# A change to a kernel

A Trainium2 kernel in Tile. Each change is traced through the code before it is run; then its result is given, and at the end why.

## The inputs

The reference program's inputs, by name, type and shape:

~~~text
L0_attn_x: float32 [16, 512, 128]
L0_attn_wave_w: float32 [16, 128]
L0_attn_wave_b: float32 [16]
L0_attn_kernel_w: float32 [512, 128]
L0_attn_kernel_b: float32 [512]
L0_attn_out_w: float32 [128, 128]
L0_ffn_w12: float32 [8, 512, 128]
L0_ffn_w3: float32 [8, 128, 256]
L0_ffn_gate_w: float32 [8, 128]
L0_c: float32 [16, 128]
L0_wmod: float32 [128, 768]
~~~

## The kernel

This version passes the check below. Parts that the changes do not touch are left out, as marked.

~~~python
from contextlib import ExitStack
import concourse.bass as bass
import concourse.tile as tile
from concourse import mybir
from concourse.masks import make_identity
from concourse._compat import with_exitstack
from concourse.ap import dram_disjoint_views
FP = mybir.dt.float32
BF = mybir.dt.bfloat16
F16 = mybir.dt.float16
I16 = mybir.dt.int16
I32 = mybir.dt.int32
U8 = mybir.dt.uint8
AF = mybir.ActivationFunctionType
ALU = mybir.AluOpType
AX = mybir.AxisListType
PSUM = bass.MemoryType.PSUM
B, L, C = 16, 512, 128
H, K = 8, 64
E, FF = 8, 256
P = 128
NT = L // P
BW = 8
NA = L // BW
NE = K + 1
NCOL = L + 2 * NE
FAR = 1.0e5
TIE = 2.0 ** -19
GRID = 32.0
LN_EPS = 1e-5
MIN_FREQ, MAX_FREQ = 1.0, 16.0
D = C // H
NQ = H // 2
GB = 4
NG = B // GB
NP = GB // 2
GR = GB * BW
PADB = 5
# ... lines 39 to 45 stand in the diff
@with_exitstack
def adaln_kernel(
    ctx: ExitStack,
    tc: tile.TileContext,
    x: bass.AP,
    wave_wT: bass.AP,
    wave_b: bass.AP,
    kernel_wT: bass.AP,
    kernel_b: bass.AP,
    out_wT: bass.AP,
    w12T: bass.AP,
    w3T: bass.AP,
    gate_wT: bass.AP,
    cT: bass.AP,
    wmod: bass.AP,
    pos: bass.AP,
    lower: bass.AP,
    out: bass.AP,
):
    nc = tc.nc
    V, S, G, T = nc.vector, nc.scalar, nc.gpsimd, nc.tensor
    def pool(name, bufs, **kw):
        return ctx.enter_context(tc.tile_pool(name=name, bufs=bufs, **kw))
    const = pool("const", 1)
    dram = pool("dram", 1, space=bass.MemoryType.DRAM)
    ps_v = pool("ps_v", 2, space=PSUM)
    ps_y = pool("ps_y", 1, space=PSUM)
    ps_m = pool("ps_m", 3, space=PSUM)
    big = pool("big", 1)
    attn_scope = ExitStack()
    work = attn_scope.enter_context(tc.tile_pool(name="work", bufs=2))
    setup_scope = ExitStack()
    setup = setup_scope.enter_context(tc.tile_pool(name="setup", bufs=1))
    def vtile(name):
        return ps_v.tile([P, 2, L], FP, tag="v", name=name)
    def mtile(name):
        return ps_m.tile([P, L], FP, tag="m", name=name)
    def load(name, src, shape, eng=None):
        t = const.tile(shape, FP, name=name)
        (eng or nc.sync).dma_start(t, src)
        return t
    xrows = x.rearrange("b (a r) d -> (b a) (r d)", r=BW)
    def load_x(p):
        t = work.tile([P, BW, C], FP, tag="xin", name="xin")
        nc.sync.dma_start(t, xrows[p * P : (p + 1) * P].rearrange("p (r d) -> p r d", r=BW))
        return t
    c_sb = load("c_sb", cT, [P, B])
    xins = [load_x(0), load_x(1)]
    wm_sb = setup.tile([P, 6 * C], FP, tag="wm", name="wm_sb")
# ... lines 95 to 97 left out
    ident = const.tile([P, P], FP, name="ident")
    make_identity(nc, ident)
    sc = const.tile([P, B], FP, name="sc")
    S.activation(sc, c_sb, AF.Sigmoid)
    V.tensor_tensor(sc, sc, c_sb, ALU.mult)
    gpt = vtile("gpt")
    gp = gpt.rearrange("p n t -> p (n t)")[0:B]
    T.matmul(gp[:, 0 : 4 * C], sc, wm_sb[:, 0 : 4 * C], start=True, stop=True)
    T.matmul(gp[:, 4 * C : 6 * C], sc, wm_sb[:, 4 * C : 6 * C], start=True, stop=True)
    modr = setup.tile([B, 6, C], FP, tag="modr", name="modr")
    S.copy(modr.rearrange("b m c -> b (m c)"), gp[:, 0 : 6 * C])
    mod_d = dram.tile([B, 6, C], FP, name="mod_d")
    gsg = setup.tile([B, C], FP, tag="gsg", name="gsg")
    V.tensor_scalar(modr[:, 1:5:3, :], modr[:, 1:5:3, :], 1.0, None, ALU.add)
    nc.sync.dma_start(mod_d[:, 0:2], modr[:, 0:2])
    for m in (2, 5):
# ... lines 114 to 116 left out
        S.activation(g, g, AF.Abs)
# ... lines 118 to 120 left out
    def rstd(rs, var, src):
        t = src.tile(list(rs.shape), FP, tag="t", name="t")
        ve = src.tile(list(rs.shape), FP, tag="ve", name="ve")
        ri, ti, vi = rs.bitcast(I32), t.bitcast(I32), ve.bitcast(I32)
        return [
            lambda: V.tensor_scalar(ve, var, LN_EPS, None, ALU.add),
            lambda: V.tensor_scalar(ti, vi, 1, None, ALU.arith_shift_right),
            lambda: V.tensor_scalar(ri, ti, -1.0, float(0x5F3759DF), ALU.mult, ALU.add),
# ... lines 129 to 140 left out
    def later(fn):
        if paced:
            late.append(fn)
# ... lines 144 to 149 left out
    class Group:
        def __init__(self, g):
            self.g, self.rws, self.zcs, self.turned = g, {}, {}, 0
        def begin(self):
            self.hT = big.tile([P, GB, NA, BW], FP, tag="hT", name="hT", bufs=2)
# ... lines 155 to 157 left out
            for p in range(NP):
                bc = work.tile([P, 2, C], FP, tag="bc1", name="bc")
                for n in range(2):
                    b = self.g * GB + 2 * p + n
                    nc.sync.dma_start(
                        bc[n * NA : (n + 1) * NA],
                        mod_d[b : b + 1, 0:2, :].to_broadcast([NA, 2, C]),
                    )
                self.bc.append(bc)
# ... lines 167 to 178 left out
        def scale(self, p, h):
            for r in (2 * h, 2 * h + 1):
                S.activation(
# ... lines 182 to 184 left out
        def modulate(self, p, h, k, eng=G):
            u = self.u[p][:, h * BW // 2 : (h + 1) * BW // 2]
            eng.tensor_tensor(
                u, u, self.bc[p][:, 1 - k : 2 - k, :].to_broadcast([P, BW // 2, C]),
                (ALU.mult, ALU.add)[k],
            )
        def store(self, p):
            u = self.u[p]
            z_d = zds[self.g, p] = dram.tile([2, NQ, L + BW, 2 * D], FP, name=f"z_d{self.g}_{p}")
            for n in range(2):
                ps = slice(n * NA, (n + 1) * NA)
# ... lines 196 to 203 left out
        def turn(self, p, h):
            hr = BW // 2
            tp = mtile("htp").rearrange("p (r b a) -> p r b a", r=hr, b=2)
            for k in range(hr):
                T.transpose(
                    tp[:, k].rearrange("p b a -> p (b a)"), self.u[p][:, h * hr + k, :], ident
                )
            later(lambda: self.turned_by(tp, p, h))
        def turned_by(self, tp, p, h):
            hr = BW // 2
            for n in range(2):
                S.copy(
                    self.hT[:, 2 * p + n, :, h * hr : (h + 1) * hr],
# ... lines 217 to 219 left out
        def pieces(self, eng=G):
# ... lines 221 to 237 left out
            out += [Work(lambda p=p, h=h: self.turn(p, h), pe=0.7, act=1.3, lag=1) for p, h in two]
            out += [Work(lambda p=p: self.store(p)) for p in range(NP)]
            return out
        def waves(self):
            wt = mtile("wt")
            for b in range(GB):
                T.matmul(
                    wt[32 * b : 32 * b + 32], wv_sb[:, b % 2, :],
                    self.hT[:, b].rearrange("p c r -> p (c r)"), start=True, stop=True,
                    skip_group_check=True,
                )
            self.wr = work.tile([P, L], FP, tag="ev", name="wr", bufs=3)
            later(lambda: S.activation(self.wr, wt, AF.Identity, bias=wvb_sb))
        def gates(self):
            tp = mtile("wtp").rearrange("p (i t) -> p i t", i=NT)
            for i in range(NT):
                T.transpose(tp[:, i, :], self.wr[:, i * P : (i + 1) * P], ident)
# ... lines 255 to 259 left out
            later(lambda: S.activation(self.tokens(self.f), tv[:, :, :, 0:H], AF.Sigmoid))
            later(lambda: S.activation(self.tokens(self.vl), tv[:, :, :, H : 2 * H], AF.Tanh))
# ... lines 262 to 283 left out
        def center(self, k):
            rfp, vcp = self.parts(R_RF, 4), self.parts(R_C, 4)
            if k == 0:
                rel = crel.unsqueeze(1).unsqueeze(3).to_broadcast([P, GB, NT, H])
# ... lines 288 to 293 left out
            if k == 1:
                rel = crel.unsqueeze(1).unsqueeze(3).to_broadcast([P, GB, NT, H])
# ... lines 296 to 307 left out
        def rows(self, b):
            tp = mtile("rtp").bitcast(BF)[:, 0:L].rearrange("p (i t) -> p i t", i=NT)
            for i in range(NT):
                T.transpose(tp[:, i, :], prm[:, b * NT + i].rearrange("p q r -> p (q r)"), idb)
            rw = self.rws[b] = work.tile([P, L], BF, tag="rw", name="rw", bufs=2 * GB)
            later(lambda: S.copy(rw, tp.rearrange("p i t -> p (i t)")))
        def ends(self, b, k):
            if k == 0:
                za = self.za = work.tile([P, 2, 2, 32], FP, tag="za", name="za")
                for s, (c, r) in enumerate(((0, 0), (NA - 1, BW - 1))):
                    V.tensor_scalar(za[:, s], hm[:, s], self.hT[:, b, c, r : r + 1], None, ALU.mult)
                zc = self.zcs[b] = work.tile([P, 2, P], FP, tag="zc", name="zc", bufs=2 * GB)
                G.memset(zc, 0.0)
                return
            zp, zc = mtile("zp")[:, 0:P], self.zcs[b]
            T.transpose(zp, self.za.rearrange("p s n k -> p (s n k)"), ident)
            for s in range(2):
                ps = slice(64 * s, 64 * s + 64)
                later(lambda ps=ps, s=s: S.copy(zc[ps, s, :], zp[ps]))
# ... lines 327 to 346 left out
    def kernel_values(gr, q, k):
        kd_ = kds[q % 2]
        kp = mtile("kp")
        T.matmul(
            kp, kw[:, q].rearrange("p k n -> p (k n)"),
            gr.hT[:, :, 16 * k : 16 * k + 16].rearrange("p b c r -> p c b r"), start=True, stop=True,
        )
        later(lambda: kernel_rows(kp, q, k))
    def kernel_rows(kp, q, k):
        kd_ = kds[q % 2]
        ev = work.tile([P, L], FP, tag="ev", name="ev", bufs=3)
        S.activation(ev, kp, AF.Identity, bias=kbc[:, q : q + 1])
        cols = slice(1 + 16 * k, 17 + 16 * k)
        nc.sync.dma_start(kd_[2 * PADB : KROWS - 2 * PADB, cols].rearrange("p c t -> p (c t)"), ev)
        for o, p0 in ((0, 0), (KROWS - 2 * PADB, P - 2)):
            nc.sync.dma_start(
                kd_[o : o + 2 * PADB, cols].rearrange("(k n) c t -> n k (c t)", n=2),
                ev[p0 : p0 + 2].unsqueeze(1).to_broadcast([2, PADB, L]),
            )
    def load_kernel(q, k):
# ... lines 367 to 370 left out
        row = 2 * (PADB + K // 2 + a0 - s1)
        src = bass.AP(
            kd_.tensor, kd_.offset + row * KW + s1 * GR,
# ... lines 374 to 379 left out
    kw = const.tile([P, NQ, K, 2], FP, name="kw")
    S.copy(
        kw.rearrange("p q k n -> p q n k"), kwr.rearrange("p (q n) k -> p q n k", n=2)
    )
    kbc = const.tile([P, NQ], FP, name="kbc")
# ... lines 385 to 388 left out
    zero = const.tile([P, 193], FP, name="zero")
    G.memset(zero, 0.0)
# ... lines 391 to 394 left out
    for kt in kts:
        G.memset(kt, 0.0)
# ... lines 397 to 406 left out
    idb = const.tile([P, P], BF, name="idb")
    V.tensor_copy(idb, ident)
    negn = const.tile([P, P], BF, name="negn")
    V.tensor_scalar(negn, ident, -SUB, None, ALU.mult)
    ones = const.tile([P, P], FP, name="ones")
    G.memset(ones, 1.0)
    wv_sb = const.tile([P, 2, 32], FP, name="wv_sb")
    wvb_sb = const.tile([P, 1], FP, name="wvb_sb")
    G.memset(wv_sb, 0.0)
    G.memset(wvb_sb, 0.0)
# ... lines 417 to 425 left out
    toki = const.tile([P, NT], I32, name="toki")
    G.iota(toki, pattern=[[P, NT]], base=0, channel_multiplier=1)
    tok = const.tile([P, NT], FP, name="tok")
    V.tensor_copy(tok, toki)
    crel = const.tile([P, NT], FP, name="crel")
    V.tensor_scalar(crel, tok, -1.0, float(L // 2), ALU.mult, ALU.add)
    gt_sb = load("gt_sb", gate_wT, [P, E])
    lower_sb = load("lower_sb", lower, [P, E * E])
    ow = const.tile([P, 2, C], FP, name="ow")
# ... lines 435 to 439 left out
    kd = const.tile([P, NQ, 2, 2, K // 2], FP, name="kd")
# ... lines 441 to 447 left out
    bd = const.tile([P, NQ], FP, name="bd")
    bnx = const.tile([P, NQ], FP, name="bnx")
    G.memset(bnx, 0.0)
# ... lines 451 to 460 left out
    par = const.tile([P, 1], FP, name="par")
# ... lines 462 to 464 left out
    npar = const.tile([P, 1], FP, name="npar")
    V.tensor_scalar(npar, par, -1.0, 1.0, ALU.mult, ALU.add)
    hsel = const.tile([P, 2, 2 * D], FP, name="hsel")
# ... lines 468 to 478 left out
    G.iota(pi, pattern=[[0, 1]], base=0, channel_multiplier=1)
# ... lines 480 to 482 left out
    for o in range(0, P, 32):
        V.tensor_scalar(s8[o : o + 32], pf[o : o + 32], float(-o), 8.0, ALU.add, ALU.mult)
# ... lines 485 to 488 left out
    for r in range(NV):
        V.tensor_scalar(jt[:, r : r + 1], a8, float(r - L // 2), None, ALU.add)
    t1 = setup.tile([P, NV + 3, NR], FP, tag="t5", name="t1")
    G.memset(t1, 0.0)
    for n in range(2):
        V.tensor_scalar(
            t1[:, 0:NV, R_RF + n : R_L : 4], jt.unsqueeze(2).to_broadcast([P, NV, 3]),
            odd[:, n : n + 1], None, ALU.mult,
        )
        V.tensor_copy(
            t1[:, 0:NV, R_C + n : R_L : 4],
            odd[:, n : n + 1].unsqueeze(2).to_broadcast([P, NV, 3]),
        )
    for k, val in enumerate((GRID, -GRID, -TIE)):
# ... lines 503 to 506 left out
    sg = setup.tile([P, 1], FP, tag="t7", name="sg")
    V.tensor_scalar(sg, msk, -1.0, 1.0, ALU.mult, ALU.add)
    V.tensor_scalar(sg[64:P], sg[64:P], -1.0, None, ALU.mult)
    ed = setup.tile([P, 1], FP, tag="t8", name="ed")
    V.tensor_scalar(ed[0:64], s8[0:64], 248.0, None, ALU.subtract)
    V.tensor_copy(ed[64:P], s8[64:P])
    V.tensor_tensor(ed, ed, sg, ALU.mult)
    for qd in range(4):
        ps, n, right = slice(32 * qd, 32 * qd + 32), qd % 2, qd >= 2
        V.tensor_copy(t1[ps, I_E, R_RF + n : R_L : 4], ed[ps].to_broadcast([32, 3]))
        V.tensor_copy(t1[ps, I_E, R_L + n : R_ONE : 2], sg[ps].to_broadcast([32, 3]))
        V.memset(t1[ps, I_0, R_RF + n : R_L : 4], -float(L // 2))
        V.memset(t1[ps, I_0, R_C + n : R_L : 4], -1.0 if right else 1.0)
        vals = (-GRID, GRID + 32.0, TIE) if right else (GRID, -GRID, -TIE)
        for k, val in enumerate(vals):
            V.memset(t1[ps, I_E : I_0 + 1, R_ONE + k : R_ONE + k + 1], val)
    nm = setup.tile([P, 1], FP, tag="t9", name="nm")
    V.tensor_scalar(nm, msk, -1.0, 1.0, ALU.mult, ALU.add)
    V.tensor_scalar(t1[:, I_E, R_ONE : R_ONE + 3], t1[:, I_E, R_ONE : R_ONE + 3], nm, None, ALU.mult)
    V.tensor_scalar(msk, msk, 64.0, None, ALU.mult)
    V.tensor_tensor(t1[:, I_E, R_ONE : R_ONE + 1], t1[:, I_E, R_ONE : R_ONE + 1], msk, ALU.add)
    V.memset(t1[0:64, I_F, R_ONE : R_ONE + 1], 1.0)
    for n, m in ((0, npar), (1, par)):
        fr = t1[64:P, I_F, R_F + n : R_F + 6 : 2]
        V.tensor_scalar(fr, ones[64:P, 0:3], m[64:P], -1.0, ALU.mult, ALU.mult)
    t4 = setup.tile([P, NV + 3, NQ, NR], BF, tag="t10", name="t4")
    V.tensor_copy(t4, t1.unsqueeze(2).to_broadcast([P, NV + 3, NQ, NR]))
    vt = const.tile([P, NV + 3, P], BF, name="vt")
    for o in range(0, NV + 3, 4):
        tp = mtile("tp").bitcast(BF)[:, 0 : 4 * P].rearrange("p (i t) -> p i t", i=4)
        for i in range(4):
            T.transpose(tp[:, i, :], t4[:, o + i].rearrange("p q r -> p (q r)"), idb)
        S.copy(vt[:, o : o + 4, :], tp)
    hm = const.tile([P, 2, 2, 32], FP, name="hm")
    for n, m in ((0, npar), (1, par)):
        for s in range(2):
            V.tensor_scalar(hm[:, s, n, :], ones[:, 0:32], m, None, ALU.mult)
    prm = const.tile([P, GB * NT, NQ, NR], BF, name="prm")
    G.memset(prm, 0.0)
    V.memset(prm[:, :, :, R_ONE : R_ONE + 3], 1.0)
    for f in first.taps():
        f.fn()
    for k in range(4):
        kernel_values(first, 1, k)
    setup_scope.close()
    cell = attn_scope.enter_context(tc.tile_pool(name="cell", bufs=2))
    lo_t = dram.tile([E * REG, 2 + C], FP, name="lo_d")
# ... lines 554 to 567 stand in the diff
        return [lambda e=e: piece(e) for e in range(E)]
    tri = const.tile([P, P], BF, name="tri")
    G.memset(tri, 1.0)
    G.affine_select(tri, tri, pattern=[[1, P]], compare_op=ALU.is_gt, fill=0.0, base=0, channel_multiplier=-1)
    oneb = const.tile([P, P], BF, name="oneb")
    G.memset(oneb, 1.0)
    regi = const.tile([P, 2, E], I32, name="regi")
    G.iota(regi, pattern=[[0, 2], [REG, E]], base=0, channel_multiplier=0)
    reg0 = const.tile([P, 2, E], FP, name="reg0")
    V.tensor_copy(reg0, regi)
    run = const.tile([P, 2, E], FP, name="run")
    V.tensor_copy(run, reg0)
    def counting(name, n, step, base):
        t = const.tile([P, n], I32, name=name + "i")
        G.iota(t, pattern=[[step, n]], base=base, channel_multiplier=0)
        f = const.tile([P, n], FP, name=name)
        V.tensor_copy(f, t)
        return f
    xm5 = counting("xm5", E, 1, 2 - (E - 1))
# ... lines 587 to 593 stand in the diff
        zi = cell.tile([P, BW + 1, 2 * D], FP, tag="zi", name="zi", bufs=4)
        src = zds[g, b // 2][b % 2, q]
        for n in range(2):
            zn = zi[n:P:2]
            nc.sync.dma_start(zn[:, 0:BW, :], src[0:L].rearrange("(a r) d -> a r d", r=BW))
            nc.sync.dma_start(
                zn[:, BW : BW + 1, :],
                src[BW : L + BW].rearrange("(a r) d -> a r d", r=BW)[:, 0:1, :],
            )
        return zi
    def mask_z(zi):
        dz = cell.tile([P, BW, 2 * D], FP, tag="dz", name="dz", bufs=4)
        return [
            lambda: G.tensor_tensor(zi, zi, hsel[:, 0:1, :].to_broadcast([P, BW + 1, 2 * D]), ALU.mult),
            lambda: G.tensor_tensor(dz, zi[:, 1 : BW + 1], zi[:, 0:BW], ALU.subtract),
        ], (zi[:, 1 : BW + 1], dz)
    ENDS = ((0, 0), (1, NA - CL))
    class Cells:
        def __init__(self, gr, q, p):
            self.gr, self.q, self.p = gr, q, p
            self.clip = [None, None]
        def load(self):
            self.zi = [load_z(self.gr.g, self.q, 2 * self.p + n) for n in range(2)]
        def mask(self, k):
            if k == 0:
                made = [mask_z(zi) for zi in self.zi]
                self.zt = [m[1] for m in made]
                self.masks = [f for m in made for f in m[0]]
            self.masks[k]()
        def begin(self):
            self.rw = [self.gr.rws[2 * self.p + n] for n in range(2)]
            self.prev, self.ready = None, []
        def row_group(self, n):
            o = 32 * ((self.q + 2 * n) % NQ)
            return slice(o, o + 32)
        def values(self, j):
            v = self.v = vtile("v")
            for n in range(2):
                g = self.row_group(n)
                T.matmul(v[:, n, :], vt[g, j, :], self.rw[n][g], start=True, stop=True)
            self.new = None
            if j < BW:
                n8 = cell.tile([P, 2, L], U8, tag="n8", name="n8", bufs=3)
                S.activation(n8, v, AF.Relu)
                self.new = cell.tile([P, 2, L], I16, tag="nk", name="nk", bufs=3)
                G.tensor_scalar(self.new, n8, 64.0, 64.0, ALU.mult, ALU.add)
        def kernel(self, j):
            kt = kts[self.q % 2]
            if j == 0:
                self.kc = cell.tile([P, 2, L], FP, tag="kc", name="kc", bufs=1)
# ... lines 644 to 647 left out
            src = bass.AP(
# ... lines 649 to 651 left out
            S.copy(self.kc.rearrange("p n (c r) -> p n c r", r=BW)[:, :, :, r0 : r0 + nr], src)
        def subtract(self, j):
            prev, self.prev = self.prev, self.new
            if j:
                for n in range(2):
                    T.matmul(
                        self.v[:, n, :], negn, prev[:, n, :].bitcast(F16), start=False, stop=True,
                        skip_group_check=True,
                    )
        def taps(self, j):
# ... lines 662 to 664 left out
            w = cell.tile([P, 2, L], FP, tag="w", name="w")
            V.scalar_tensor_tensor(w, v, -0.5, self.kc, ALU.is_gt, ALU.mult)
            xx = cell.tile([P, 2, L], FP, tag="xx", name="xx")
            V.scalar_tensor_tensor(xx, v, TIE + 0.5, w, ALU.add, ALU.mult)
            self.ready.append((r, w, xx))
        def contract(self):
            r, w, xx = self.ready.pop(0)
            if r == 0:
                self.y = ps_y.tile([P, L], FP, tag="y", name="y")
            for k, m in ((1, xx), (0, w)):
                for n in range(2):
                    o = 64 * k + 32 * n
                    T.matmul(
                        self.y[o : o + 32], self.zt[n][k][:, r, :], m[:, n, :], start=(r == 0),
                        stop=(r == BW - 1), skip_group_check=True,
                    )
        def clip_count(self, n):
# ... lines 682 to 684 left out
            for t, i in ((ce, I_E), (ck, I_0)):
                for s, c0 in ENDS:
                    ps = slice(64 * s, 64 * s + 64)
                    T.matmul(
# ... lines 689 to 691 left out
            for s, c0 in ENDS:
                T.matmul(
                    kc[64 * s : 64 * s + 64], kd[:, q, s].rearrange("p n k -> p (n k)"),
                    self.gr.hT[:, b, c0 : c0 + CL].rearrange("p c r -> p (c r)"), start=True, stop=True,
                )
            later(lambda: self.clip_out(n, ce, ck, kc))
        def clip_out(self, n, ce, ck, kc):
            q, N = self.q, CL * BW
            cn = cell.tile([P, 2, N], I32, tag="cn", name="cn")
            S.activation(cn[:, 0], ce, AF.Relu)
            S.activation(cn[:, 1], ck, AF.Relu)
            kb = cell.tile([P, N], FP, tag="kb", name="kb", bufs=1)
            S.activation(kb, kc, AF.Identity, bias=bd[:, q : q + 1])
            self.clip[n] = (cn, kb)
        def clip_weight(self, n):
            cn, kb = self.clip[n]
            ct = cell.tile([P, CL * BW], FP, tag="ct", name="ct", bufs=1)
            V.scalar_tensor_tensor(ct, cn[:, 0], 32.0, cn[:, 1], ALU.min, ALU.min)
            wc = cell.tile([P, CL * BW], FP, tag="wc", name="wc")
            V.tensor_tensor(wc, kb, ct, ALU.mult)
            self.clip[n] = wc
        def clip_add(self):
            for s, c0 in ENDS:
                for n in range(2):
                    zc = self.gr.zcs[2 * self.p + n]
                    T.matmul(
                        self.y[32 * n : 32 * n + 32, BW * c0 : BW * (c0 + CL)],
                        zc[:, s, self.q * 2 * D : (self.q + 1) * 2 * D],
                        self.clip[n], start=False, stop=False, skip_group_check=True,
                    )
        def take(self):
            ys = self.ys = cell.tile([P, L], FP, tag="ys", name="ys", bufs=1)
            S.copy(ys, self.y)
        def finish(self, eng=G):
            fp = mtile("fp")
            for n in range(2):
                g = self.row_group(n)
                for o in (32 * n, 64 + 32 * n):
                    T.matmul(
                        fp[o : o + 32], vt[g, I_F, o : o + 32], self.rw[n][g], start=True, stop=True,
                        skip_group_check=True,
                    )
            later(lambda: self.times(fp, eng))
        def times(self, fp, eng):
            fs = cell.tile([P, L], FP, tag="fs", name="fs", bufs=1)
            S.copy(fs, fp)
            yg = self.yg = cell.tile([P, L], FP, tag="yg", name="yg", bufs=2)
            eng.tensor_tensor(yg, self.ys, fs, ALU.mult)
        def keep(self):
            self.y_d = dram.tile([P, L], FP, name=f"y_d{self.gr.g}_{self.q}_{self.p}")
            nc.sync.dma_start(self.y_d, self.yg)
    P_LO, S_HI, H2, X1, GB2, P_HI, TOK = 0, 1, 2, 2 + C, 2 + 2 * C, 2 + 3 * C, 3 + 3 * C
    WROW = 4 + 3 * C
    class Dispatch:
        def __init__(self, gr, cs):
            self.cs = cs
            self.b0 = gr.g * GB + 2 * cs[0].p
            self.po = [None, None]
        def begin(self):
            self.w = [work.tile([P, NT, WROW], FP, tag="wrow", name="wrow", bufs=4) for _ in range(2)]
            self.gb = work.tile([P, 2, C], FP, tag="gb", name="gb", bufs=1)
            self.yl, self.xt = [], []
            for n in range(2):
                b = self.b0 + n
                t = work.tile([P, NT, C], FP, tag="xt", name="xt", bufs=2)
                nc.sync.dma_start(t, x[b].rearrange("(i p) d -> p i d", p=P))
                self.xt.append(t)
                nc.sync.dma_start(self.gb[:, n, :], mod_d[b : b + 1, 2, :].to_broadcast([P, C]))
                nc.sync.dma_start(
                    self.w[n][:, :, GB2:P_HI], mod_d[b : b + 1, 5:6, :].to_broadcast([P, NT, C])
                )
                self.yl.append([cell.tile([P, L], FP, tag="yl", name="yl", bufs=4) for _ in range(2)])
                for q in range(NQ - 1):
                    self.rows_of(n, q, self.cs[q].y_d)
        def rows_of(self, n, q, src):
            for k in range(2):
                o, i = 64 * (q % 2) + 32 * k, 64 * k + 32 * n
                nc.sync.dma_start(self.yl[n][q // 2][o : o + 32], src[i : i + 32])
        def load_last(self):
            for n in range(2):
                self.rows_of(n, NQ - 1, self.cs[-1].yg)
# ... lines 773 to 776 left out
        def load_shift(self):
            self.bc = []
            for m in range(2):
                b = self.b0 + m
                bc = work.tile([P, 2, C], FP, tag="bc", name="bc2")
                nc.sync.dma_start(bc, mod_d[b : b + 1, 3:5, :].to_broadcast([P, 2, C]))
                self.bc.append(bc)
        def multiply(self, n, k):
            po = mtile("po")[:, 0 : 2 * C].rearrange("p (i d) -> p i d", i=2)
            for i in range(2):
                for h in range(2):
                    o = (2 * k + i) * P
                    T.matmul(
                        po[:, i], self.yl[n][h][:, o : o + P], ow[:, h, :],
                        start=(h == 0), stop=(h == 1), skip_group_check=True,
                    )
            x1 = self.w[n][:, 2 * k : 2 * k + 2, X1:GB2]
            later(
                lambda: V.tensor_tensor(
                    x1, po, self.gb[:, n : n + 1, :].to_broadcast([P, 2, C]), ALU.mult
                )
            )
        def add(self, n, eng=G):
# ... lines 800 to 815 left out
        def scale(self, n, both=False):
            w = self.w[n]
            for i in range(NT):
# ... lines 819 to 825 left out
                S.activation(
# ... lines 827 to 829 left out
        def modulate(self, n, k, eng=G):
            h2, bc = self.w[n][:, :, H2:X1], self.bc[n]
            eng.tensor_tensor(
                h2, h2, bc[:, 1 - k : 2 - k, :].to_broadcast([P, NT, C]), (ALU.mult, ALU.add)[k]
            )
        def transpose(self, n):
            if n == 0:
                self.hT = work.tile([P, 2, L], FP, tag="h2T", name="h2T", bufs=1)
            tp = mtile("ntp").rearrange("p (i t) -> p i t", i=NT)
            for i in range(NT):
                T.transpose(tp[:, i, :], self.w[n][:, i, H2:X1], ident)
            later(lambda: S.copy(self.hT[:, n, :], tp.rearrange("p i t -> p (i t)")))
        def scores(self):
            sp = mtile("sp")[:, 0 : 2 * NT * E].rearrange("p (i e) -> p i e", e=E)
            for k in range(2 * NT):
                n, i = divmod(k, NT)
                T.matmul(
                    sp[:, k, :], self.hT[:, n, i * P : (i + 1) * P], gt_sb, start=True, stop=True
                )
            self.s = work.tile([P, 2 * NT, E], FP, tag="s", name="s", bufs=1)
            later(lambda: S.copy(self.s, sp))
        def ranks(self, k):
# ... lines 852 to 854 left out
            if k == 0:
                ge = cell.tile([P, n2 * E * E], FP, tag="ge", name="ge", bufs=1)
                ge = self.ge = ge.rearrange("p (i e f) -> p i e f", i=n2, e=E)
                V.tensor_tensor(
                    ge, s.unsqueeze(2).to_broadcast(full), s.unsqueeze(3).to_broadcast(full), ALU.is_ge
                )
            elif k == 1:
                low = lower_sb.rearrange("p (e f) -> p e f", e=E).unsqueeze(1).to_broadcast(full)
                V.tensor_tensor(self.ge, self.ge, low, ALU.mult)
            elif k == 2:
                row = self.row = work.tile([P, n2, E], FP, tag="row", name="rowsum", bufs=1)
                V.tensor_reduce(row, self.ge, AX.X, ALU.add)
# ... lines 867 to 869 left out
        def pick(self):
            n2, row, col = 2 * NT, self.row, self.col
            full = [P, n2, E]
            V.tensor_tensor(row, row, col, ALU.subtract)
            top = self.top = work.tile(full, FP, tag="top", name="top", bufs=1)
            V.tensor_tensor(top, row, xm5.unsqueeze(1).to_broadcast(full), ALU.is_lt)
            V.tensor_tensor(col, top, k8.unsqueeze(1).to_broadcast(full), ALU.mult)
# ... lines 877 to 881 left out
        def shares(self):
# ... lines 883 to 886 left out
            V.tensor_tensor(ms, oh, self.s.unsqueeze(2).to_broadcast([P, n2, 2, E]), ALU.mult)
# ... lines 888 to 891 left out
            for n in range(2):
                df, w = self.df[:, n * NT : (n + 1) * NT], self.w[n]
                S.activation(w[:, :, P_LO : P_LO + 1], df, AF.Sigmoid)
                S.activation(w[:, :, P_HI : P_HI + 1], df, AF.Sigmoid, scale=-1.0)
        def count(self):
            ob, k2 = self.ob, 2 * E
            rk = mtile("rk")
            for n in range(2):
                o = n * (NT + 1) * k2
                for i in range(NT):
                    for k in range(i + 1):
                        T.matmul(
                            rk[:, o + i * k2 : o + i * k2 + k2], tri if k == i else oneb,
                            ob[:, n * NT + k, :], start=(k == 0), stop=(k == i),
                            skip_group_check=True,
                        )
                for k in range(NT):
                    T.matmul(
                        rk[:, o + NT * k2 : o + NT * k2 + k2], oneb, ob[:, n * NT + k, :],
                        start=(k == 0), stop=(k == NT - 1), skip_group_check=True,
# ... lines 912 to 914 left out
            later(lambda: S.copy(self.rk, rk[:, 0:m]))
        def places(self, k):
            k2 = 2 * E
            sl, rf = self.ms, run.rearrange("p s e -> p (s e)")
            if k < 2:
                o = k * (NT + 1) * k2
                V.tensor_tensor(
                    sl[:, k * NT : (k + 1) * NT].rearrange("p i s e -> p i (s e)"),
                    self.rk[:, o : o + NT * k2].rearrange("p (i k) -> p i k", k=k2),
                    rf.unsqueeze(1).to_broadcast([P, NT, k2]), ALU.add,
                )
                V.tensor_tensor(rf, rf, self.rk[:, o + NT * k2 : o + NT * k2 + k2], ALU.add)
            elif k == 2:
                V.tensor_tensor(sl, sl, self.oh, ALU.mult)
                pl = self.pl = work.tile([P, 2 * NT, 2], FP, tag="pl", name="pl", bufs=1)
                V.tensor_reduce(pl, sl, AX.X, ALU.add)
                self.at = big.tile([P, 2, 2 * NT], I32, tag="at", name="at", bufs=2)
                V.tensor_copy(self.at.rearrange("p s i -> p i s"), pl)
            else:
                for n in range(2):
                    w = self.w[n]
                    V.tensor_scalar(
                        w[:, :, S_HI : S_HI + 1], self.pl[:, n * NT : (n + 1) * NT, 1:2],
                        -float(SKIP), None, ALU.add,
                    )
                    V.tensor_scalar(
                        w[:, :, TOK : TOK + 1], tok.unsqueeze(2), 1.0,
                        float((self.b0 + n) * L - SKIP), ALU.mult, ALU.add,
                    )
        def put(self, k, s):
            name, o, m = (("lo", P_LO, 2 + C), ("hi", H2, 3 * C + 2))[s]
            n, i = divmod(k, NT)
            G.indirect_dma_start(
                views[name][self.b0 * NT + k],
                bass.IndirectOffsetOnAxis(ap=self.at[:, s, k : k + 1], axis=0),
                self.w[n][:, i, o : o + m], None,
            )
        def make(self, last=False):
            e = V if last else G
# ... lines 954 to 956 left out
            out = [
                Work(lambda n=n, k=k: self.multiply(n, k), 6 * int(n == k == 0), pe=0.8, dve=0.4)
                for n in range(2) for k in range(2)
            ]
            out += [Work(lambda: self.add(0, e), 1, pool=1.1), Work(lambda: self.add(1, e), pool=1.1)]
            out += [
                Work(lambda n=n, h=h: self.moments(n, h), int(n == h == 0), dve=0.9)
                for n in range(2) for h in range(2)
            ]
            out += [Work(lambda: root.extend(self.root()))]
            out += [Work(lambda: [root.pop(0)() for _ in range(4)], dve=0.9) for _ in range(3)]
            out += [Work(self.shift, dve=0.2)]
            out += two(lambda n: self.scale(n, last), 1, act=1.2)
            for k in range(2):
                out += two(lambda n, k=k: self.modulate(n, k, e), 1 - k, pool=1.1)
            return out
        def sort(self):
            out = [Work(lambda n=n: self.transpose(n), 1 - n, pe=0.7, act=0.6) for n in range(2)]
            out += [Work(self.scores, 1, pe=1.0, act=0.2)]
            out += [
                Work(lambda k=k: self.ranks(k), int(k == 0), dve=(0.7, 0.7, 0.7, 1.0)[k]) for k in range(4)
            ]
            out += [Work(self.pick, dve=1.1), Work(self.shares, dve=1.0, act=0.8)]
            out += [Work(self.count, 1, pe=1.2, act=0.3)]
            out += [
                Work(lambda k=k: self.places(k), int(k == 0), dve=(0.5, 0.5, 0.9, 0.8)[k]) for k in range(4)
            ]
            return out
        def puts(self):
            return [
                Work(lambda k=k, s=s: self.put(k, s), int(k == s == 0), pool=1.3)
                for s in range(2) for k in range(2 * NT)
            ]
    wx = {}
    def load_w12():
        t = kts[0].rearrange("p s n t -> p (s n t)")
        wx[0] = t[:, 0 : E * 2 * FF].rearrange("p (e f) -> p e f", e=E)
        nc.sync.dma_start(wx[0], w12T)
    def load_w3():
        t = big.tile([P, GB, NA, BW], FP, tag="hT", name="w3_sb", bufs=2)
        wx[1] = t.rearrange("p b c r -> p (b c r)").rearrange("p (e f) -> p e f", e=E)
        nc.sync.dma_start(wx[1], w3T.rearrange("p e n c -> p e (n c)"))
    tab = const.tile([P, 2, 2, NTL], I32, name="tab")
    sk = const.tile([P, 2, NTL], FP, name="sk")
    def tile_table():
        def small(name, shape, dt=FP):
# ... lines 1003 to 1009 stand in the diff
            ) if n > 64 else t
        cnt = small("cnt", [P, 2, E])
# ... lines 1012 to 1018 stand in the diff
        low = lower_sb.rearrange("p (e f) -> p e f", e=E).unsqueeze(1).to_broadcast([P, 2, E, E])
        V.tensor_tensor(sq, tl.unsqueeze(2).to_broadcast([P, 2, E, E]), low, ALU.mult)
        upto = small("upto", [P, 2, E])
        V.tensor_reduce(upto, sq, AX.X, ALU.add)
        V.tensor_tensor(upto, upto, tl, ALU.add)
        dc = small("dc", [P, 2, E - 1])
        V.tensor_tensor(dc, cnt[:, :, 1:E], cnt[:, :, 0 : E - 1], ALU.subtract)
        full = [P, 2, NTL, E - 1]
        past = small("past", full)
        V.tensor_tensor(
            past, upto[:, :, 0 : E - 1].unsqueeze(2).to_broadcast(full),
            kf.unsqueeze(1).unsqueeze(3).to_broadcast(full), ALU.is_le,
        )
        ef = small("ef", [P, 2, NTL])
        V.tensor_reduce(ef, past, AX.X, ALU.add)
        pm = small("pm", full)
        V.tensor_tensor(pm, past, tl[:, :, 0 : E - 1].unsqueeze(2).to_broadcast(full), ALU.mult)
        V.tensor_reduce(sk, pm, AX.X, ALU.add)
        V.tensor_tensor(sk, kf.unsqueeze(1).to_broadcast([P, 2, NTL]), sk, ALU.subtract)
        V.tensor_scalar(sk, sk, float(MT), None, ALU.mult)
        V.tensor_tensor(pm, past, dc.unsqueeze(2).to_broadcast(full), ALU.mult)
        bs = small("bs", [P, 2, NTL])
        V.tensor_reduce(bs, pm, AX.X, ALU.add)
        V.tensor_tensor(bs, bs, cnt[:, :, 0:1].to_broadcast([P, 2, NTL]), ALU.add)
        V.tensor_scalar(bs, bs, -float(MT), 0.0, ALU.add, ALU.max)
        V.tensor_tensor(bs, bs, sk, ALU.min)
        V.tensor_tensor(sk, sk, bs, ALU.subtract)
        V.scalar_tensor_tensor(bs, ef, float(REG), bs, ALU.mult, ALU.add)
        V.tensor_copy(tab[:, :, 0, :], bs)
        V.tensor_copy(tab[:, :, 1, :], ef)
    filling = fill(lo_t, 2 + C) + fill(hi_t, 3 * C + 2) + fill(yh_t, C)
    ET = mybir.EngineType
    IN_ORDER = {ET.PE, ET.Activation, ET.DVE, ET.Pool, ET.SP}
    NS = BW + 1
    groups = [first] + [Group(g) for g in range(1, NG)]
    order = [(g, q, p) for g in range(NG) for q in range(NQ) for p in range(NP)]
    order[-3], order[-2] = order[-2], order[-3]
    ENDING = NG * NQ - 2
    cs = [Cells(groups[g], q, p) for g, q, p in order]
    by = dict(zip(order, cs))
    PER = NQ * NP * NS
    total = len(cs) * NS
    class Line:
        def __init__(self):
            self.items, self.last = [], -9
        def step(self, s, room):
# ... lines 1065 to 1078 left out
    room = dict(bank=0, pe=0.0, dve=0.0, act=0.0, pool=0.0)
    begun, put_out = [], []
    last = Dispatch(groups[-1], [by[NG - 1, q, NP - 1] for q in range(NQ)])
    def rows_job(g, p, ahead=False):
        d = Dispatch(groups[g], [by[g, q, p] for q in range(NQ)])
        def begin():
# ... lines 1085 to 1090 left out
            begun.append(d)
# ... lines 1092 to 1096 left out
        def sort():
            sorting.items += d.sort() + [Work(lambda: (putting.items.extend(d.puts()), put_out.append(d)))]
# ... lines 1099 to 1104 left out
    def between(s):
# ... lines 1106 to 1110 left out
        for e, k in dict(pe=1.2, dve=1.0 if i else 3.2, act=1.8 if i else 1.3, pool=2.1).items():
# ... lines 1112 to 1159 left out
            elif i == 4:
                begun[-1].load_last()
                making.last = s - 4
        if u == len(cs) - 1:
            if i == 2:
                load_w12()
                load_w3()
            elif i == 6:
                last.begin()
                last.load_shift()
            room.update(pe=2.0, dve=2.0, act=3.0, pool=4.0)
        lines = (putting, preparing, sorting, making) if g < NG - 1 else (sorting, making, putting)
        for line in lines:
            line.step(s, room)
        if s % PER == PER - 1:
            preparing.drain()
    with tc.manual_schedule(engines=IN_ORDER):
        paced.append(True)
        cs[0].load()
        for k in range(4):
            cs[0].mask(k)
        for s in range(total + 2):
            u, i = divmod(s, NS)
            if s < total:
                if i == 0:
                    cs[u].begin()
                cs[u].values(i)
            if s >= 2 and (s - 2) % NS:
                cs[(s - 2) // NS].contract()
            if s < total:
                cs[u].subtract(i)
                cs[u].kernel(i)
                flush()
                between(s)
                cs[u].taps(i)
        flush()
        paced.clear()
        cs[-1].take()
        cs[-1].finish(V)
        making.drain()
        sorting.drain()
        last.load_last()
        putting.drain()
        for w in last.make(True) + last.sort():
            w.fn()
        for w in last.puts():
            w.fn()
# ... lines 1207 to 1255 stand in the diff
        ph, k, row, po = (t[n] for n in ("ph", "k", "row", "po"))
        c0, c1 = ((P_LO, S_HI), (P_HI - H2, TOK - H2))[ph]
        full = [P, NT, C]
# ... lines 1259 to 1267 stand in the diff
        )
        if ph:
            V.tensor_tensor(o, o, t["yl"], ALU.add)
            V.tensor_tensor(o, o, row[:, :, GB2 - H2 : P_HI - H2], ALU.mult)
            V.tensor_tensor(o, o, row[:, :, X1 - H2 : GB2 - H2], ALU.add)
        for i in range(NT):
            dst = out_v[k * NT + i].rearrange("b l d -> (b l) d") if ph else views["yh"][k * NT + i]
            G.indirect_dma_start(
# ... lines 1276 to 1297 stand in the diff
    p = np.arange(P)
    pos = np.zeros((P, NT, NCOL), np.float32)
    jp = np.arange(L)
    j = BW * (jp % NA) + jp // NA
    edge = BW * np.arange(NE) - BW * K // 2
    for i in range(NT):
        tok = (BW * (p % NA) + 2 * i + p // NA)[:, None]
        pos[:, i, :L] = j[None, :] - tok
        left = np.minimum(edge[None, :], -tok)
        left[:, K] = -tok[:, 0]
        right = np.maximum(edge[None, :], L - 1 - tok)
        right[:, 0] = L - 1 - tok[:, 0]
        pos[:, i, L : L + NE] = left
        pos[:, i, L] = -FAR
        pos[:, i, L + NE :] = right
        pos[:, i, NCOL - 1] = FAR
    lower = (np.arange(E)[None, :] < np.arange(E)[:, None]).astype(np.float32)
    return pos, np.ascontiguousarray(np.broadcast_to(lower.reshape(1, -1), (P, E * E)))
def kernel(
    L0_attn_x, L0_attn_wave_w, L0_attn_wave_b, L0_attn_kernel_w, L0_attn_kernel_b,
    L0_attn_out_w, L0_ffn_w12, L0_ffn_w3, L0_ffn_gate_w, L0_c, L0_wmod,
):
    import numpy as np
    import concourse.bacc as bacc
    from concourse.bass_utils import run_bass_kernel_spmd
    pos, lower = _tables()
    arrays = {
        "x": L0_attn_x,
        "wave_wT": np.asarray(L0_attn_wave_w).reshape(H, 2, C).transpose(2, 1, 0).reshape(C, 2 * H),
        "wave_b": np.asarray(L0_attn_wave_b).reshape(H, 2).T.reshape(2 * H),
        "kernel_wT": np.asarray(L0_attn_kernel_w).T,
        "kernel_b": L0_attn_kernel_b,
        "out_wT": np.asarray(L0_attn_out_w).T,
        "w12T": np.asarray(L0_ffn_w12).transpose(2, 0, 1),
        "w3T": np.asarray(L0_ffn_w3).reshape(E, C, FF // P, P).transpose(3, 0, 2, 1),
        "gate_wT": np.asarray(L0_ffn_gate_w).T,
        "cT": np.asarray(L0_c).T,
        "wmod": L0_wmod,
        "pos": pos,
        "lower": lower,
    }
    arrays = {f"in_{k}": np.ascontiguousarray(v) for k, v in arrays.items()}
    nc = bacc.Bacc("TRN2", target_bir_lowering=False, num_devices=1)
    args = [
        nc.dram_tensor(k, v.shape, mybir.dt.from_np(v.dtype), kind="ExternalInput").ap()
        for k, v in arrays.items()
    ]
    args.append(nc.dram_tensor("out_0", (B, L, C), FP, kind="ExternalOutput").ap())
# ... lines 1346 to 1349 left out
~~~

## The check

Each version is built for the chip and then run in the instruction-level simulator with its race detector on. The run must end, and the outputs must be finite and agree with the reference within bounds. A version can fail by a data race, a semaphore race, a deadlock, NaN or inf, wrong values, a read of memory that it has not written, or a refusal by the build. The simulator fills memory that was never written with NaN and refuses most reads of bytes that still belong to an earlier tile. Tile gives a tile its slot at its first write; tiles of one tag take their slots in the order in which the code first writes them, while other ready work may be reordered; a deadlock over slots is found when the kernel is built. The race detector takes semaphore waits and drains, with what follows from them, as order. Queue order serves between TensorE's matmuls and transposes, except in the row-tile case below; on another engine it does not order a compute instruction's write after an earlier compute instruction's read, whatever the distance. It also counts as data races, when nothing orders them, two engines on one PSUM bank and 32-partition quadrant, reads included; two matmuls from different row tiles of one tiling mode into one bank and quadrant; and two Pool instructions in which different Q7 cores both read or both write the same 16 partitions, the cores being counted from each operand's start partition. A wait on an engine's compute instruction covers its earlier compute instructions. Most reads of SBUF or PSUM bytes last written under another tensor's name are refused, padding included.

## Change 1, to the kernel above

~~~diff
--- before.py
+++ after.py
@@ -39,7 +39,9 @@
 NSLOT = NA + 1
 CL = 33
 REG = B * L
-MT = 512
+MT = 256
+MI = MT // P
+TW = 2
 NTL = B * L // MT + E - 2
 SKIP = 2 * E * REG
 SUB = 2.0 ** 18
@@ -554,14 +556,14 @@
     hi_t = dram.tile([E * REG, 3 * C + 2], FP, name="hi_d")
     yh_t = dram.tile([E * REG, C], FP, name="yh_d")
     views = {}
-    for name, t, n in (("lo", lo_t, B * NT), ("hi", hi_t, B * NT), ("yh", yh_t, NTL * NT)):
+    for name, t, n in (("lo", lo_t, B * NT), ("hi", hi_t, B * NT), ("yh", yh_t, NTL * MI)):
         views[name] = dram_disjoint_views(t, n)
     def fill(t, width):
         m = MT * width // P
         w = next(d for d in range(193, 0, -1) if m % d == 0)
         def piece(e):
             nc.sync.dma_start(
-                t[e * REG : e * REG + MT, :].rearrange("(p i) w -> p (i w)", i=NT).rearrange(
+                t[e * REG : e * REG + MT, :].rearrange("(p i) w -> p (i w)", i=MI).rearrange(
                     "p (j k) -> p j k", k=w),
                 zero[:, 0:w].unsqueeze(1).to_broadcast([P, m // w, w]),
             )
@@ -587,7 +589,7 @@
     k8 = counting("k8", E, -1, E)
     kf = counting("kf", NTL, 1, 0)
     rpi = const.tile([P, NT], I32, name="rpi")
-    G.iota(rpi, pattern=[[1, NT]], base=0, channel_multiplier=NT)
+    G.iota(rpi, pattern=[[0, TW], [1, MI]], base=0, channel_multiplier=MI)
     rp = const.tile([P, NT], FP, name="rp")
     V.tensor_copy(rp, rpi)
     def load_z(g, q, b):
@@ -1003,7 +1005,8 @@
             n = 1
             for k in shape[1:]:
                 n *= k
-            t = cell.tile([P, L], dt, tag="yg", name=name) if n > 64 else const.tile(shape, dt, name=name)
+            tag = dict(past="w", pm="xx").get(name, "yg")
+            t = cell.tile([P, L if tag == "yg" else 2 * L], dt, tag=tag, name=name) if n > 64 else const.tile(shape, dt, name=name)
             return t[:, 0:n].rearrange(
                 *{3: ("p (a b) -> p a b",), 4: ("p (a b c) -> p a b c",)}[len(shape)],
                 **dict(zip("abc", shape[1:-1])),
@@ -1012,7 +1015,7 @@
         V.tensor_tensor(cnt, run, reg0, ALU.subtract)
         tli = small("tli", [P, 2, E], I32)
         V.tensor_scalar(tli, cnt, float(MT - 1), None, ALU.add)
-        V.tensor_scalar(tli, tli, 9, None, ALU.arith_shift_right)
+        V.tensor_scalar(tli, tli, 8, None, ALU.arith_shift_right)
         tl = small("tl", [P, 2, E])
         V.tensor_copy(tl, tli)
         sq = small("sq", [P, 2, E, E])
@@ -1207,49 +1210,65 @@
         tile_table()
     attn_scope.close()
     moe = pool("moe", 2)
-    out_v = dram_disjoint_views(out, NTL * NT)
+    out_v = dram_disjoint_views(out, NTL * MI)
     def front(ph, k):
         width = (2 + C, 3 * C + 2)[ph]
-        at = nc.sync.value_load(tab[0:1, ph, 0, k : k + 1], min_val=0, max_val=E * REG - MT)
-        row = moe.tile([P, NT, width], FP, tag=f"row{ph}", name=f"row{ph}", bufs=(4, 6)[ph])
-        nc.sync.dma_start(
-            row, (lo_t, hi_t)[ph][bass.ds(at, MT), :].rearrange("(p i) w -> p i w", i=NT)
-        )
-        yl = None
-        if ph:
-            yl = moe.tile([P, NT, C], FP, tag="yl", name="yl2", bufs=3)
-            nc.sync.dma_start(yl, yh_t[bass.ds(at, MT), :].rearrange("(p i) w -> p i w", i=NT))
-        e = S.value_load(tab[0:1, ph, 1, k : k + 1], min_val=0, max_val=E - 1)
-        wc = moe.tile([P, 2 * FF + FF // P * C], FP, tag="wcp", name="wcp", bufs=3)
-        S.copy(wc[:, 0 : 2 * FF], wx[0][:, bass.ds(e, 1), :].rearrange("p o f -> p (o f)"))
-        S.copy(wc[:, 2 * FF :], wx[1][:, bass.ds(e, 1), :].rearrange("p o f -> p (o f)"))
-        return dict(ph=ph, k=k, row=row, yl=yl, wc=wc)
+        t = dict(ph=ph, k=k, wc=[], at=[])
+        row = t["row"] = moe.tile([P, NT, width], FP, tag=f"row{ph}", name=f"row{ph}", bufs=(4, 6)[ph])
+        for n in range(TW):
+            at = nc.sync.value_load(
+                tab[0:1, ph, 0, TW * k + n : TW * k + n + 1], min_val=0, max_val=E * REG - MT
+            )
+            t["at"].append(at)
+            nc.sync.dma_start(
+                row[:, MI * n : MI * n + MI], (lo_t, hi_t)[ph][bass.ds(at, MT), :].rearrange("(p i) w -> p i w", i=MI)
+            )
+        return t
+    def load_lo(t):
+        yl = t["yl"] = moe.tile([P, NT, C], FP, tag="yl", name="yl2", bufs=3)
+        for n, at in enumerate(t["at"]):
+            nc.sync.dma_start(
+                yl[:, MI * n : MI * n + MI], yh_t[bass.ds(at, MT), :].rearrange("(p i) w -> p i w", i=MI)
+            )
+    def weights(t):
+        for n in range(TW):
+            k = TW * t["k"] + n
+            e = S.value_load(tab[0:1, t["ph"], 1, k : k + 1], min_val=0, max_val=E - 1)
+            wc = moe.tile([P, 2 * FF + FF // P * C], FP, tag="wcp", name="wcp", bufs=3 * TW)
+            S.copy(wc[:, 0 : 2 * FF], wx[0][:, bass.ds(e, 1), :].rearrange("p o f -> p (o f)"))
+            S.copy(wc[:, 2 * FF :], wx[1][:, bass.ds(e, 1), :].rearrange("p o f -> p (o f)"))
+            t["wc"].append(wc)
     def turn(t):
         o = H2 if t["ph"] == 0 else 0
         tp = mtile("ntp").rearrange("p (i t) -> p i t", i=NT)
         for i in range(NT):
             T.transpose(tp[:, i, :], t["row"][:, i, o : o + C], ident)
-        t["hT"] = moe.tile([P, MT], FP, tag="h2", name="h2")
+        t["hT"] = moe.tile([P, NT * P], FP, tag="h2", name="h2")
         S.copy(t["hT"], tp.rearrange("p i t -> p (i t)"))
     def hidden(t, n):
-        wc, hT = t["wc"], t["hT"]
+        hT = t["hT"]
         if n == 0:
-            t["hid"] = moe.tile([P, 2, MT], FP, tag="hid", name="hid")
+            t["hid"] = moe.tile([P, 2, NT * P], FP, tag="hid", name="hid")
         hp = vtile("hp")
         for m in range(2):
             o = m * FF + n * P
-            T.matmul(hp[:, m, :], wc[:, o : o + P], hT, start=True, stop=True)
-        sl = moe.tile([P, MT], FP, tag="fs", name="sl")
+            for w in range(TW):
+                here = slice(MT * w, MT * w + MT)
+                T.matmul(
+                    hp[:, m, here], t["wc"][w][:, o : o + P], hT[:, here], start=True, stop=True,
+                    skip_group_check=True,
+                )
+        sl = moe.tile([P, NT * P], FP, tag="fs", name="sl")
         S.activation(sl, hp[:, 0, :], AF.Silu)
         V.tensor_tensor(t["hid"][:, n, :], sl, hp[:, 1, :], ALU.mult)
     def output(t):
-        wc, hid = t["wc"], t["hid"]
+        hid = t["hid"]
         po = t["po"] = mtile("po").rearrange("p (i d) -> p i d", i=NT)
         for i in range(NT):
             for n in range(FF // P):
                 o = 2 * FF + n * C
                 T.matmul(
-                    po[:, i, :], hid[:, n, i * P : (i + 1) * P], wc[:, o : o + C],
+                    po[:, i, :], hid[:, n, i * P : (i + 1) * P], t["wc"][i // MI][:, o : o + C],
                     start=(n == 0), stop=(n == FF // P - 1),
                 )
     def put_out(t):
@@ -1259,9 +1278,12 @@
         o = moe.tile(full, FP, tag="o", name="o", bufs=3)
         V.tensor_tensor(o, po, row[:, :, c0 : c0 + 1].to_broadcast(full), ALU.mult)
         sk_ = moe.tile([P, NT, 1], FP, tag="skp", name="skp")
-        V.tensor_scalar(
-            sk_, rp.unsqueeze(2), sk[:, ph, k : k + 1], float(SKIP), ALU.is_lt, ALU.mult
-        )
+        for n in range(TW):
+            here = slice(MI * n, MI * n + MI)
+            V.tensor_scalar(
+                sk_[:, here], rp[:, here].unsqueeze(2), sk[:, ph, TW * k + n : TW * k + n + 1],
+                float(SKIP), ALU.is_lt, ALU.mult,
+            )
         at = moe.tile([P, NT, 1], I32, tag="to", name="to", bufs=4)
         V.scalar_tensor_tensor(
             at, row[:, :, c1 : c1 + 1], float(SKIP), sk_, ALU.add, ALU.add
@@ -1276,22 +1298,27 @@
                 dst, bass.IndirectOffsetOnAxis(ap=at[:, i, :], axis=0), o[:, i, :], None,
                 bounds_check=(E * REG - 1, B * L - 1)[ph], oob_is_err=False,
             )
-    tiles = [(ph, k) for ph in range(2) for k in range(NTL)]
-    with tc.manual_schedule(engines={ET.PE, ET.Activation, ET.DVE, ET.Pool}):
+    tiles = [(ph, k) for ph in range(2) for k in range(NTL // TW)]
+    with tc.manual_schedule(engines={ET.PE, ET.Activation, ET.DVE, ET.Pool, ET.SP}):
         cur, old = front(*tiles[0]), None
+        weights(cur)
         turn(cur)
         for n in range(len(tiles) + 1):
             nxt = front(*tiles[n + 1]) if n + 1 < len(tiles) else None
             if cur:
+                if cur["ph"]:
+                    load_lo(cur)
                 hidden(cur, 0)
+            if nxt:
+                turn(nxt)
             if old:
                 output(old)
             if cur:
                 hidden(cur, 1)
+            if nxt:
+                weights(nxt)
             if old:
                 put_out(old)
-            if nxt:
-                turn(nxt)
             cur, old = nxt, cur
 def _tables():
     import numpy as np
~~~

### Trace

1. The diff in order.
 - Constants: `MT` 512 to 256, `MI` = 2, `TW` = 2, so `NTL` = 8192/256 + 6 = 38.
 - `views["yh"]` gets `NTL * MI` = 76 views, and `fill` rearranges with `i=MI`.
 - `rpi` gets a two-dimensional iota pattern.
 - `small` sends `past` to tag "w" and `pm` to tag "xx", and the shift goes from 9 to 8.
 - `front` loads a pair of tiles into one `row`. `load_lo` and `weights` are split out of it, and "wcp" gets 6 buffers.
 - `hidden` issues two matmuls per bank, `output` picks `wc[i // MI]`, and `put_out` writes `sk_` in two halves.
 - The last loop moves `turn(nxt)` and puts SP in program order.

2. Is 38 tiles per phase enough, and is it even? A lo expert is never 7 and a hi expert never 0, if lo and hi are the sorted two choices, so seven experts carry 8192 rows. The sum of ceilings is at most floor((8192 + 7·255)/256) = 38. The pairs number 19, with `TW * k + n` running 0,1 … 36,37. `tab` is [P,2,2,38], so every index is inside. The shift by 8 of `cnt + 255` agrees with `MT`.

3. `fill`: lo has m = 256·130/128 = 260 and w = 130. hi has m = 772 and w = 193, the full width of `zero`. yh has m = 256 and w = 128. Each piece covers 256 rows. A tile starts at `min(max(cnt - 256, 0), sk)`. With cnt < 256 it reads the filled rows 0..255, and with cnt ≥ 256 it ends at or before cnt. The largest address is 7·8192 + 7936 = 65280, equal to `E*REG - MT`. No unwritten row is reached in lo or hi.

4. View indices: `k * NT + i` runs from 0 to 18·4 + 3 = 75, against 76 views of `yh` and `out`. That matches.

5. `rpi`: pattern [[0,2],[1,2]] gives four values per partition, 2p, 2p+1, 2p, 2p+1. This is the row number under "(p i) w -> p i w" with i = 2, repeated for both halves. The output is [P,4] while the pattern has two dimensions. The element counts agree, and a two-dimensional pattern is already used for `regi`. Whether the builder wants equal ranks is not shown, so this stays a small doubt.

6. `small`: which names exceed 64 elements now? `sq` has 128, `past` and `pm` 2·38·7 = 532, and `ef` and `bs` 76 each, which used to be const tiles. Three tiles now share tag "yg", which has two slots. Do they deadlock? `sq` is first written first and last read by `tensor_reduce(upto, sq, …)`. `ef` takes the second slot. `bs` is first written after that, by `tensor_reduce(bs, pm, …)`, when `sq` is finished. `ef` and `bs` then live together to the two `tab` copies, in two slots. The earlier "yg" tiles were read by the DMAs of `keep` and `load_last`, all issued before. No cycle forms.

7. 532 elements do not fit [P, 512], hence the [P, 2*L] tiles under "w" and "xx". Those match the 4096 bytes of the existing [P,2,L] tiles. The views take 0:532, `past` and `pm` are fully written before being read, and padding is not read. The older `w` and `xx` tiles end with the final `contract`.

8. `front` and the halves: tile n of the pair lands in `row[:, 2n : 2n+2]`. `turn` puts group i in columns 128i, so half w is columns 256w..256w+255, exactly `here`. `output` for i = 0,1 uses `wc[0]`, and for i = 2,3 `wc[1]`. `sk_` halves use `TW * k + n`, the same pairing. Both halves of `sk_` are written before `at` reads them.

9. `hidden`: each bank `hp[:, m]` takes two matmuls, columns 0..255 then 256..511, both `start=True`. Does the second damage the first? The Trainium skill's PSUM page says the first-matmul flag clears bits over the bank and not data. Each group is one matmul, so no later accumulation depends on the cleared bits. The data is intact when Silu and the multiply read it. Those two read different banks, as m = 0 and m = 1.

10. Slots, in a middle trip n = 10.
 - "row0" has 4 buffers and tiles 9, 10, 11 live.
 - "h2" has 2: tile 11 is copied while 10 is live, and 9 was last read in trip 9.
 - "hid" has 2: 9 and 10.
 - "wcp" has 6: `weights(11)` needs the pair of tile 8, whose `output` was in trip 9.
 - PSUM "m" has 3: `ntp` of 11, then `po` of 9, each drained in the trip.
 
 `turn(nxt)` waits on a row DMA whose issue came at the head of the trip. Nothing waits on a later item of its own queue.

11. SP is now in order. Trip n issues `front(n+1)`, then `load_lo(n)`. "yl" has 3 buffers, and at most two are live when the next is taken. `at` values are kept across one trip, so about four are alive, and the unchanged range limits apply.

12. Does `load_lo` read `yh` before it is scattered? At trip 19, cur is (1,0) and old is (0,18). `load_lo(cur)` comes before `put_out(old)`. So the hi pair of tiles 0,1 is loaded before lo tiles 36,37 are written. Is a needed row among them? Lo tiles ascend by expert, and a row's hi expert exceeds its lo expert. The first hi tiles are expert 1 and at most its neighbours, fed by the lowest lo experts, while tiles 36,37 are the last lo expert or empty. Empty ones carry `sk - bs` ≥ 256, or zero-filled rows whose index is `SKIP`, out of bounds and dropped. Only an extreme routing would make them meet. The earlier code loaded its first hi tile with two lo tiles still to come, 1024 rows against 512 here, so exposure shrinks. The scatter of pair 18 is traced after this load, and SP does not wait on it, so no cycle arises. From trip 20 all lo scatters precede the load.

13. Space: "wcp" grows by 3·3072 = 9216 bytes in `moe`. `moe` opens after `attn_scope.close()` frees `work` and `cell`, whose printed tiles (wrow alone 24832 bytes) exceed what `moe` holds, about 92 KiB. The whole total cannot be formed from the printed lines.

14. Last trip, n = 38: cur and nxt are None, and `output` and `put_out` serve tile 37 of the list. No guard is missed; `t["yl"]` was set in trip 37.

15. Weighing: no fault is certain. The riskiest access is the `yh` read of `load_lo` at trip 19, closed by expert order: the rows of hi tiles 0,1 come from low lo experts. The iota's rank is the remaining builder doubt. A pass is forecast.

Verdict before the run: it passes the check (chance of passing: 80 in 100).

### Result

The version passed the check. It also gave the right result on a Trainium2 chip.

## Why change 1 passed

A near version deadlocked:

~~~text
DeadlockException: Deadlock detected!
Tile pm_11194 (needed by I-11195, InstTensorTensor from kernel.py::1037) is waiting for a slot of tag 'w' of pool 'cell' (bufs=2); all of that tag's slots are held by ef_11192, past_11190.
If the tiles on a line above must be live at the same time, raise bufs= for their tag or give some of them another tag.
  line 1370, in kernel: with tile.TileContext(nc) as tc:
~~~

From that version to this one (the hunks that bear on the fault; 3 others are left out):

~~~diff
--- before.py
+++ after.py
@@ -1006,5 +1006,6 @@
             for k in shape[1:]:
                 n *= k
-            t = cell.tile([P, 2 * L], dt, tag="w", name=name) if n > 64 else const.tile(shape, dt, name=name)
+            tag = dict(past="w", pm="xx").get(name, "yg")
+            t = cell.tile([P, L if tag == "yg" else 2 * L], dt, tag=tag, name=name) if n > 64 else const.tile(shape, dt, name=name)
             return t[:, 0:n].rearrange(
                 *{3: ("p (a b) -> p a b",), 4: ("p (a b c) -> p a b c",)}[len(shape)],
~~~

The place most easily broken is the slot count in `tile_table`. With `NTL` at 38, `ef` and `bs` have 2·38 = 76 elements, so both pass `n > 64` and join `sq`, `past` and `pm` in `cell`. The line that keeps this right is `tag = dict(past="w", pm="xx").get(name, "yg")`.

In write order: `sq` takes a "yg" slot and is finished once `upto` is reduced. `past` takes a "w" slot, `ef` the second "yg" slot, `pm` an "xx" slot. `bs` can reuse the slot of `sq`. `past` must last until `V.tensor_tensor(pm, past, dc…)`, and `ef` until it is copied to `tab`.

The near version put all five in tag "w". Its message says that `pm_11194`, needed by a tensor-tensor instruction, waits for a slot of "w" with `bufs=2`, held by `ef_11192` and `past_11190`. The first multiply into `pm` itself reads `past`, and `ef` is read only after `bs` is built from `pm`, so neither holder could be released first. The deciding rule, that every live tile of a tag holds one of its `bufs` slots until its last access (here its last reader), comes from the message and the code. The three other differing hunks are not printed; they are marked as not bearing on the fault.

The trace in hindsight. The forecast was right. Steps 6 and 7 decided it: `sq`, `ef` and `bs` never need three "yg" slots, while `past` and `pm` have tags of their own; the near version's message confirms that these lifetimes overlap. No step that decides the outcome is false; step 13's "about 92 KiB" is a slip of units, as the printed `moe` tiles come to about 92,500 bytes, some 90 KiB. Step 15 ranked the `yh` read as riskiest, whereas the printed failure concerns slots.

The pass settles the iota pattern of step 5 and the space total left open in step 13. Step 2 rests on unprinted lines for the sorted choices. Step 12 rests on routing: at trip 19 `load_lo(cur)` does precede `put_out(old)`, and the pass covers only the tested inputs; a routing that puts rows of lo tiles 36 and 37 into hi tiles 0 and 1 is not run.

To carry over. When a change in tile size pushes small tables over a threshold into shared tags, list the tiles of each tag in first-write order with their last accesses, and check that the number alive together never exceeds `bufs`.
